# A change to a kernel

A Trainium2 kernel in raw Bass. Each change is traced through the code before it is run; then its result is given, and at the end why.

## The inputs

The reference program's inputs, by name, type and shape:

~~~text
x: float32 [32, 128, 2048]
cond_128: float32 [32, 128]
fside_S_0: float32 [128]
L0_cond_weight: float32 [128, 32, 9]
L0_cond_c_weight: float32 [128, 128]
L1_cond_W0: float32 [128, 128]
L1_cond_b0: float32 [128]
L1_cond_W1: float32 [128, 128]
L1_cond_b1: float32 [128]
L1_cond_W2: float32 [128, 8]
L1_cond_b2: float32 [8]
L1_cond_weight: float32 [8, 128, 128, 1]
L1_cond_bias_k: float32 [8, 128]
L2_cond_W0: float32 [128, 128]
L2_cond_b0: float32 [128]
L2_cond_W1: float32 [128, 128]
L2_cond_b1: float32 [128]
L2_cond_W2: float32 [128, 8]
L2_cond_b2: float32 [8]
L2_cond_weight: float32 [8, 128, 128, 1]
L2_cond_bias_k: float32 [8, 128]
L3_cond_weight: float32 [128, 32, 9]
L3_cond_c_weight: float32 [128, 128]
~~~

## The kernel

This version passes the check below. Parts that the changes do not touch are left out, as marked.

~~~python
from contextlib import ExitStack
import concourse.bass as bass
from concourse import mybir
F32 = mybir.dt.float32
F32R = mybir.dt.float32r
ALU = mybir.AluOpType
ACT = mybir.ActivationFunctionType
AX = mybir.AxisListType
N, C, L = 32, 128, 2048
G = 4
GC = C // G
TAPS, PAD = 9, 4
PH = C // GC
S = L // PH
JB = 3
SLOTS = PH * JB + PH - 1
FIRST = PH - 1
K = 8
D = 128
DMA = 16
RELAY = G * DMA
ATT = 2 * K
BIAS = 2 * G + 1
def conditioned_residual_kernel(nc, x, cond, side, conv0_w, ctx0_w, mix1, mix2, conv3_w, ctx3_w, out):
    ctx = ExitStack()
    with ctx:
        def sb(name, shape, dt=F32):
            return ctx.enter_context(nc.sbuf_tensor(name, shape, dt))
        def sem(name):
            return ctx.enter_context(nc.semaphore(name))
# ... lines 31 to 35 left out
        y_tap = sb("y_tap", [C, G, S])
        y_phase = sb("y_phase", [C, PH, S])
        y_hi = sb("y_hi", [C, PH, S], F32R)
        y_lo = sb("y_lo", [C, PH, S], F32R)
        z_phase = sb("z_phase", [C, PH, S])
# ... lines 41 to 49 left out
        mix2_wT = sb("mix2_wT", [C, K, C])
# ... lines 51 to 56 left out
        att_tab = sb("att_tab", [C, N, ATT])
        att_cur = [sb(f"att_cur{i}", [C, ATT]) for i in range(2)]
        agg = sb("agg", [C, 2, N])
        bias_tab = sb("bias_tab", [C, N + 2, BIAS])
        bias_cur = [sb(f"bias_cur{i}", [C, BIAS]) for i in range(2)]
        ident = sb("ident", [C, C])
        ones = sb("ones", [GC, C])
        o0, o1 = out_sb[0], out_sb[1]
        padded0 = o0[:, 0:GC * SLOTS].rearrange("o (c k) -> o c k", k=SLOTS)
        conv0_in = o0[:, 480:480 + GC * TAPS].rearrange("o (c k) -> o c k", k=TAPS)
        padded3 = o0[:, 768:768 + GC * SLOTS].rearrange("o (c k) -> o c k", k=SLOTS)
        conv3_in = o0[:, 1248:1248 + GC * TAPS].rearrange("o (c k) -> o c k", k=TAPS)
        side_rep = [o0[0:1, 1536:2048], z_phase[0:1, 3, :]]
        windows = [b[:, :, :].rearrange("c p s -> c (p s)")[:, 0:JB * PH * C]
                   .rearrange("o (j q m) -> o j q m", j=JB, q=PH) for b in (z_phase, z_tap)]
        z3 = z_tap[:, 3, :]
        ctx_in = [z3[:, 128 * l:128 * l + 128] for l in range(2)]
        condT = z3[:, 256:256 + N]
        cond_in = z3[0:N, 288:416]
        ctx_rep = [o1[:, 512 * l:512 * l + 512] for l in range(2)]
        side_in = sb("side_in", [1, C])[:, :]
        mlp_w = [[o1[:, 1024 + 256 * l + 128 * m:1152 + 256 * l + 128 * m] for m in range(2)] for l in range(2)]
        mlp_b = [[o1[:, 1536 + 2 * l + m:1537 + 2 * l + m] for m in range(2)] for l in range(2)]
        key_w = [o1[:, 1544 + K * l:1544 + K * l + K] for l in range(2)]
        key_b = [o1[0:1, 1560 + K * l:1560 + K * l + K] for l in range(2)]
# ... lines 82 to 90 left out
        att_inv = [soft[:, 36 + l:37 + l] for l in range(2)]
        attT_sb = sb("attT_sb", [K, 2, N])
        spread = sb("spread", [N, N, 2 * K])
        mix2_in = y_phase[:, :, :].rearrange("c p s -> c (p s)")[:, 0:K * C].rearrange("o (k i) -> o k i", i=C)
        ps = ctx.enter_context(nc.psum_tensor("ps", [C, 8, 512], F32))
        conv_w_in = [sem(f"conv_w_in{l}") for l in range(2)]
        ctx_w_in = [sem(f"ctx_w_in{l}") for l in range(2)]
        cond_arrived = sem("cond_arrived")
        side_arrived = sem("side_arrived")
        hidden_w_in = [sem(f"hidden_w_in{m}") for m in range(2)]
        hidden_b_in = sem("hidden_b_in")
        key_arrived = sem("key_arrived")
        bias_k_in = sem("bias_k_in")
        mix1_arrived = sem("mix1_arrived")
        mix2_arrived = sem("mix2_arrived")
        ident_step = sem("ident_step")
# ... lines 107 to 109 left out
        taps_hi_done = [sem(f"taps_hi_done{l}") for l in range(2)]
        taps_lo_done = [sem(f"taps_lo_done{l}") for l in range(2)]
        condT_psum = sem("condT_psum")
        condT_done = sem("condT_done")
        ctxT_psum = sem("ctxT_psum")
        ctx_rep_done = sem("ctx_rep_done")
        side_rep_done = sem("side_rep_done")
        warm = sem("warm")
        bias_psum = sem("bias_psum")
        bias_tab_done = sem("bias_tab_done")
# ... lines 120 to 129 left out
        att_tab_done = sem("att_tab_done")
# ... lines 131 to 135 left out
        mix2T_psum = sem("mix2T_psum")
        mix2T_done = sem("mix2T_done")
# ... lines 138 to 162 left out
        def wait(eng, s, value):
            if not isinstance(value, int) or value > 0:
                eng.wait_ge(s, value)
        class Step:
            def __init__(self, half, parity):
                self.half, self.parity, self.i = half, parity, 2 * half + parity
            def has(self, d):
                return not isinstance(self.half, int) or 0 <= self.i + d < N
            def early(self, d):
                return isinstance(self.half, int) and self.i + d < FILL
            def at(self, i):
                return isinstance(self.half, int) and self.i == i
            def par(self, d):
                return (self.parity + d) % 2
            def pair(self, d):
                return self.half + (self.parity + d) // 2
        FILL = 4
        LOOP = (2, (N - 4) // 2)
        def steps(eng, one):
            for i in range(2 * LOOP[0]):
                one(Step(i // 2, i % 2) if i else first)
            with eng.Fori(LOOP[0], LOOP[1]) as half:
                one(Step(half, 0))
                one(Step(half, 1))
            for i in range(2 * LOOP[1], N + 2):
                one(last_full if i == N - 1 else Step(i // 2, i % 2))
        first = Step(0, 0)
        last_full = Step((N - 1) // 2, (N - 1) % 2)
        REPEAT = ("d (g o q) -> d g q o", "d (g q o) -> d g q o")
        def window_bank(l, j):
            return (j, (4, 5, 7)[j])[l]
        def mix_banks(t):
            return (4, 5, 0, 1) if t.has(0) else (6, 7, 0, 1)
        def x_splits(b):
            return 2 * (b + G)
        @block.sync
        def _(sp):
            def count(value):
                return value if isinstance(value, int) else sp.snap(sp.to_reg(value))
            def load_x(t, d):
                b, read = count(t.i + d), count(t.i + d - 1)
                src = x[b]
                wait(sp, x_phased, read)
                sp.dma_start(x_in[t.par(d)][:, :], src).then_inc(x_loaded[t.par(d)], DMA)
            def relay_x(t, d):
                b = t.i + d
                written, read = count(b + 1), 0 if t is first and d == 0 else count(x_splits(b - 1))
                wait(sp, x_split, read)
                wait(sp, x_phased, written)
                for g in range(G):
                    sp.dma_start(x_tap[:, g, :], x_phase[GC * g:GC * g + GC, :, :])\
                      .then_inc(x0_relaid[g] if t is first and d == 0 else x_relaid, DMA)
# ... lines 215 to 233 left out
            def one(t):
# ... lines 235 to 244 left out
                if not t.has(0):
                    store(t)
            sp.dma_start(conv0_in, conv0_w).then_inc(conv_w_in[0], DMA)
            for h in range(2):
                sp.dma_start(x_in[0][:, h * L // 2:(h + 1) * L // 2], x[0, :, h * L // 2:(h + 1) * L // 2])\
                  .then_inc(x0_halves[h], DMA)
            relay_x(first, 0)
            load_x(first, 1)
            sp.dma_start(mix2_in, mix2[6].rearrange("k o i -> o k i")).then_inc(mix2_arrived, DMA)
            sp.dma_start(mix1_w[:, :, :], mix1[6].rearrange("k o i -> o k i")).then_inc(mix1_arrived, DMA)
            relay_x(first, 1)
            load_x(first, 2)
            sp.wait_ge(mix2T_psum, 2)
            steps(sp, one)
            b = N - 1
            for g in range(G):
                sp.wait_ge(out_evac, G * PH * b + PH * (g + 1))
                sp.wait_ge(out_evac_half, PH // 2 * (G + g + 1))
                sp.dma_start(out[b, GC * g:GC * g + GC, :], out_sb[b % 2][GC * g:GC * g + GC, :])\
                  .then_inc(out_stored[b % 2], DMA)
            sp.wait_ge(out_stored[0], DMA * (N // 2))
            sp.wait_ge(out_stored[1], DMA * (N // 2 - 1 + G))
        def pad_taps(eng, l, src, dst):
            eng.memset(dst, 0.0).then_inc(padded_step[l], 1)
            eng.wait_ge(conv_w_in[l], DMA)
            eng.wait_ge(padded_step[l], 1)
            eng.tensor_copy(dst[:, :, FIRST:FIRST + TAPS], src).then_inc(padded_step[l], 1)
            eng.wait_ge(ident_step, 2)
            eng.wait_ge(padded_step[l], 2)
            for g in range(G):
                r = slice(GC * g, GC * g + GC)
                eng.tensor_tensor(out=dst[r, :, FIRST + PAD], in0=dst[r, :, FIRST + PAD],
                                  in1=ident[r, GC * g:GC * g + GC], op=ALU.add).then_inc(padded_step[l], 1)
# ... lines 278 to 285 left out
        def _(pool):
            pool.memset(ident[:, :], 0.0).then_inc(ident_step, 1)
            pool.wait_ge(ident_step, 1)
            pool.affine_select(out=ident[:, :], in_=ident[:, :], compare_op=ALU.not_equal, fill=1.0, base=0,
                               pattern=[[-1, C]], channel_multiplier=1).then_inc(ident_step, 1)
            pool.memset(ones[:, :], 1.0).then_inc(ident_step, 1)
            pool.memset(bias_tab[:, :, :], 0.0).then_inc(ident_step, 1)
            for l, m in enumerate((mix1, mix2)):
                pool.dma_start(mlp_b[l][0], m[1].rearrange("(c a) -> c a", a=1)).then_inc(hidden_b_in, DMA)
                pool.dma_start(mlp_b[l][1], m[3].rearrange("(c a) -> c a", a=1)).then_inc(hidden_b_in, DMA)
            pool.wait_ge(side_arrived, DMA)
            for l in range(2):
                rep = side_rep[l].rearrange(REPEAT[l], g=G, q=PH)
                for q in range(PH):
                    pool.tensor_copy(rep[:, :, q, :], side_in.rearrange("d (g o) -> d g o", g=G))\
                        .then_inc(side_rep_done, 1)
            for l, m in enumerate((mix1, mix2)):
                pool.dma_start(key_w[l], m[4]).then_inc(key_arrived, DMA)
                pool.dma_start(key_b[l], m[5].rearrange("(a k) -> a k", a=1)).then_inc(key_arrived, DMA)
            for buf in x_hi + x_lo + z_hi + z_lo:
                pool.memset(buf[:, :, 0:S + 2:S + 1].bitcast(F32), 0.0).then_inc(halo_done, 1)
            for l, m in enumerate((mix1, mix2)):
                pool.dma_start(bias_k[l], m[7]).then_inc(bias_k_in, DMA)
            pad_taps(pool, 1, conv3_in, padded3)
            cut_windows(pool, 1, padded3)
        HALOS = 8
        @block.scalar
        def _(act):
            def phase_x(t, d):
                b = t.i + d
                act.wait_ge(x_loaded[t.par(d)], DMA * (t.pair(d) + t.par(d)))
                if t is first and d == 1:
                    for g in range(G):
                        act.wait_ge(x0_relaid[g], DMA)
                else:
                    act.wait_ge(x_relaid, RELAY * (b - 1))
                act.activation(x_phase[:, :, :], x_in[t.par(d)][:, :].rearrange("c (s p) -> c p s", p=PH),
                               ACT.Copy).then_inc(x_phased, 1)
            def high_x(t, d):
                b, p = t.i + d, t.par(d)
                act.wait_ge(x_relaid, RELAY * b)
                wait(act, conv0_done, G * (b - 1))
                act.wait_ge(x_split, x_splits(b - 1))
                act.activation(x_hi[p][:, :, 1:S + 1], x_tap[:, :, :], ACT.Copy).then_inc(x_split, 1)
            def copy_bias(t):
                wait(act, y_evac, G * (t.i - 1))
                wait(act, z_evac, 2 * (t.i - 2))
                wait(act, out_evac, G * PH * (t.i - 3))
                n = 2 * G if t.at(1) else BIAS
                act.activation(bias_cur[t.par(0)][:, 0:n], bias_tab[:, t.i, 0:n], ACT.Copy).then_inc(bias_done, 1)
            def evac_y(t, g):
                b = t.i
                if g == 0:
                    act.wait_ge(bias_done, b + 1)
                    wait(act, y_relaid, RELAY * b)
                act.wait_ge(conv0_done, G * b + g + 1)
                act.activation(y_tap[:, g, :], ps[:, g, :], ACT.Identity,
                               bias=bias_cur[t.par(0)][:, g:g + 1]).then_inc(y_evac, 1)
            def evac_z(t):
                b = t.i - 1
                act.wait_ge(bias_done, t.i + 1)
                if t.at(1):
                    act.wait_ge(mixed_first, 1)
                wait(act, z_relaid, RELAY * b)
                for h in range(2):
                    act.wait_ge(mix_done, PH * b + 2 * h + 2)
                    bank = mix_banks(t)[2 * h]
                    act.activation(z_phase[:, 2 * h:2 * h + 2, :], ps[:, bank:bank + 2, :], ACT.Identity,
                                   bias=bias_cur[t.par(0)][:, 2 * G:BIAS]).then_inc(z_evac, 1)
            def evac_out(t, groups=range(G)):
                b = t.i - 2
                act.wait_ge(bias_done, t.i + 1)
                wait(act, out_stored[t.par(0)], DMA * t.pair(-2))
                o = out_sb[t.par(0)][:, :].rearrange("c (s p) -> c p s", p=PH)
                for g in groups:
                    act.wait_ge(conv3_done, G * b + g + 1)
                    mine = PH if t.has(0) else PH // 2
                    for q in range(mine):
                        act.activation(o[GC * g:GC * g + GC, q, :], ps[GC * q:GC * q + GC, 2 + g, :], ACT.Identity,
                                       bias=bias_cur[t.par(0)][GC * q:GC * q + GC, G + g:G + g + 1])\
                           .then_inc(out_evac, PH // mine)
            def taps_high(l, j):
                hi, view = ((taps0_hi, "r g (o q) -> r g q o"), (taps3_hi, "r g (q o) -> r g q o"))[l]
                act.wait_ge(windows_done[l], j + 1)
                act.activation(hi[:, j, :, :].rearrange(view, q=PH),
                               ps[:, window_bank(l, j), :].rearrange("r (q g o) -> r g q o", q=PH, g=G), ACT.Copy)\
                   .then_inc(taps_hi_done[l], 1)
            def gelus(m):
                act.wait_ge(hidden_psum, m + 1)
                act.wait_ge(hidden_b_in, 4 * DMA)
                for l in range(2):
                    act.activation(hid[l][m], ps[:, 6, 64 + 32 * (2 * m + l):96 + 32 * (2 * m + l)], ACT.Gelu,
                                   bias=mlp_b[l][m]).then_inc(hidden_done, 1)
            def one(t):
                if t is not first:
                    copy_bias(t)
                    for g in range(G):
# ... lines 383 to 385 left out
                            high_x(t, 1)
                        if g == 1 and t.has(2):
                            phase_x(t, 2)
                        if g > 0 and t.at(1):
                            taps_high(1, g - 1)
                if t.has(-1):
                    evac_z(t)
                if t.at(N):
                    evac_out(last_full, range(G - 1, G))
                if t.has(-2):
                    evac_out(t, range(G - 1) if t is last_full else range(G))
            act.dma_start(cond_in, cond).then_inc(cond_arrived, DMA)
            act.wait_ge(ident_step, 3)
            act.activation(att_cur[0][0:1, 0:1], ones[0:1, 0:1], ACT.Gelu).then_inc(warm, 1)
            act.dma_start(mlp_w[0][0], mix1[0]).then_inc(hidden_w_in[0], DMA)
            act.dma_start(mlp_w[1][0], mix2[0]).then_inc(hidden_w_in[0], DMA)
            act.dma_start(mlp_w[0][1], mix1[2]).then_inc(hidden_w_in[1], DMA)
            act.dma_start(mlp_w[1][1], mix2[2]).then_inc(hidden_w_in[1], DMA)
            act.dma_start(ctx_in[0], ctx0_w).then_inc(ctx_w_in[0], DMA)
            act.dma_start(side_in, side.rearrange("(a c) -> a c", a=1)).then_inc(side_arrived, DMA)
            act.dma_start(ctx_in[1], ctx3_w).then_inc(ctx_w_in[1], DMA)
            for j in range(JB):
                taps_high(0, j)
            act.wait_ge(ctxT_psum, 2)
            for l in range(2):
                rep = ctx_rep[l].rearrange(REPEAT[l], g=G, q=PH)
                for q in range(PH):
                    act.activation(rep[:, :, q, :], ps[:, 7, 128 * l:128 * l + 128].rearrange("d (g o) -> d g o", g=G),
                                   ACT.Copy).then_inc(ctx_rep_done, 1)
            gelus(0)
            gelus(1)
            act.dma_start(conv3_in, conv3_w).then_inc(conv_w_in[1], DMA)
            phase_x(first, 1)
            act.wait_ge(max_done, 2)
            for l in range(2):
                act.activation(att_exp[l], ps[0:N, 6, 192 + K * l:192 + K * l + K], ACT.Exp,
                               bias=att_max[l], accum_out=att_sum[l]).then_inc(exp_done, 1)
            high_x(first, 1)
            act.wait_ge(bias_tab_done, 1)
            copy_bias(first)
            evac_y(first, 0)
            evac_y(first, 1)
            evac_y(first, 2)
            evac_y(first, 3)
            for h in range(2):
                act.wait_ge(mix2T_psum, h + 1)
                act.activation(mix2_wT[:, 4 * h:4 * h + 4, :].rearrange("i k o -> i (k o)"), ps[:, 4 + h, :],
                               ACT.Copy).then_inc(mix2T_done, 1)
            phase_x(first, 2)
            steps(act, one)
        @block.vector
        def _(dve):
            def split(done, before, hi, lo, src, high=True):
                if high:
                    dve.tensor_copy(hi, src).then_inc(done, 1)
                dve.wait_ge(done, before + 1)
                dve.tensor_tensor(out=lo, in0=src, in1=hi.bitcast(F32), op=ALU.subtract).then_inc(done, 1)
            def split_x(t, d):
                b, p = t.i + d, t.par(d)
                dve.wait_ge(x_relaid, RELAY * b)
                wait(dve, conv0_done, G * (b - 1))
                split(x_split, x_splits(b - 1), x_hi[p][:, :, 1:S + 1], x_lo[p][:, :, 1:S + 1], x_tap[:, :, :],
                      high=not t.early(d))
            def split_y(t):
                b = t.i
                dve.wait_ge(y_relaid, RELAY * (b + 1))
                wait(dve, mix_done, PH * b)
                split(y_split, 2 * b, y_hi[:, :, :], y_lo[:, :, :], y_phase[:, :, :])
            def split_z(t):
                b, p = t.i - 2, t.par(-2)
                dve.wait_ge(z_relaid, RELAY * (b + 1))
                wait(dve, conv3_done, G * (b - 1))
                split(z_split, 2 * b, z_hi[p][:, :, 1:S + 1], z_lo[p][:, :, 1:S + 1], z_tap[:, :, :])
            def mix_matrices(t):
                b, cur = t.i, att_cur[t.par(0)]
                dve.tensor_copy(cur[:, :], att_tab[:, b, :]).then_inc(cur_done, 1)
                dve.wait_ge(cur_done, b + 1)
                wait(dve, prod_done, b)
                for k in range(K):
                    for l, (w, mat, acc) in enumerate(((mix1_w, mat1, acc1), (mix2_wT, mat2T, acc2))):
                        src, dst = (acc, mat) if k % 2 else (mat, acc)
                        if k:
                            dve.wait_ge(mats_step, 2 * K * b + 2 * (k - 1) + l + 1)
                        dve.scalar_tensor_tensor(out=dst[:, :], in0=w[:, k, :], scalar=cur[:, K * l + k:K * l + k + 1],
                                                 in1=(src if k else ident)[:, :], op0=ALU.mult, op1=ALU.add)\
                           .then_inc(mats_step, 1)
            def split_product(t, d):
                b = t.i + d
                dve.wait_ge(prod_done, b + 1)
                wait(dve, mix_done, PH * b)
                split(prod_split, 2 * b, prod_hi[:, :], prod_lo[:, :], ps[:, 6, 0:C])
            def one(t):
                if t.at(1) or t.at(2):
                    split_product(t, -1)
                if t.at(1):
                    taps_low(1)
                if t.has(-2) and not t.at(N + 1):
                    split_z(t)
                if t.has(1):
# ... lines 485 to 493 left out
                    evac_half(t)
                if t.at(N):
                    split_last_z()
            def taps_low(l):
                hi, lo, view = ((taps0_hi, taps0_lo, "r g (o q) -> r g q o"),
                                (taps3_hi, taps3_lo, "r g (q o) -> r g q o"))[l]
                for j in range(JB):
                    dve.wait_ge(taps_hi_done[l], j + 1)
                    dve.tensor_tensor(out=lo[:, j, :, :].rearrange(view, q=PH),
                                      in0=ps[:, window_bank(l, j), :].rearrange("r (q g o) -> r g q o", q=PH, g=G),
                                      in1=hi[:, j, :, :].rearrange(view, q=PH).bitcast(F32), op=ALU.subtract)\
                       .then_inc(taps_lo_done[l], 1)
            def bias_table(l):
                dve.tensor_copy(bias_tab[:, 2 * l:2 * l + N, G * l:G * l + G],
                                ps[:, 7, 256 + 128 * l:384 + 128 * l].rearrange("c (g n) -> c n g", g=G))\
                   .then_inc(bias_tab_done, 1)
            pad_taps(dve, 0, conv0_in, padded0)
            cut_windows(dve, 0, padded0)
            dve.wait_ge(condT_psum, 1)
            dve.tensor_copy(condT, ps[:, 6, 0:N]).then_inc(condT_done, 1)
            for h in range(2):
                dve.wait_ge(x0_halves[h], DMA)
                half = dve.tensor_copy(x_phase[:, :, h * S // 2:(h + 1) * S // 2],
                                       x_in[0][:, h * L // 2:(h + 1) * L // 2].rearrange("c (s p) -> c p s", p=PH))
            half.then_inc(x_phased, 1)
            taps_low(0)
            dve.wait_ge(halo_done, HALOS)
            for g in range(G):
                dve.wait_ge(x0_relaid[g], DMA)
                split(x_split, 2 * g, x_hi[0][:, g, 1:S + 1], x_lo[0][:, g, 1:S + 1], x_tap[:, g, :])
            dve.wait_ge(logits_psum, 1)
            for l in range(2):
                dve.tensor_reduce(out=att_max[l], in_=ps[0:N, 6, 192 + K * l:192 + K * l + K], axis=AX.X, op=ALU.max,
                                  negate=True).then_inc(max_done, 1)
            dve.wait_ge(bias_psum, 1)
            dve.wait_ge(ident_step, 4)
            bias_table(0)
            bias_table(1)
            for l in range(2):
                dve.wait_ge(exp_done, l + 1)
                dve.reciprocal(att_inv[l], att_sum[l]).then_inc(att_step, 1)
# ... lines 535 to 538 left out
                              in0=soft[:, 16:32].rearrange("n (a k) -> n a k", a=1).to_broadcast([N, N, 2 * K]),
                              in1=ident[0:N, 0:N].rearrange("n (m a) -> n m a", a=1).to_broadcast([N, N, 2 * K]),
                              op=ALU.mult).then_inc(spread_done, 1)
            split_x(first, 1)
            dve.wait_ge(attT_psum, 1)
            dve.tensor_copy(attT_sb[:, :, :], ps[0:K, 6, 256:320].rearrange("k (l n) -> k l n", l=2))\
               .then_inc(attT_done, 1)
            dve.wait_ge(att_tab_psum, 1)
            dve.tensor_copy(att_tab[:, :, :], ps[:, 4, :].rearrange("c (n k) -> c n k", n=N)).then_inc(att_tab_done, 1)
            dve.wait_ge(agg_psum, 1)
            dve.tensor_copy(agg[:, :, :], ps[:, 6, 320:384].rearrange("c (l n) -> c l n", l=2)).then_inc(agg_done, 1)
            dve.wait_ge(mix1_arrived, DMA)
            dve.wait_ge(mix2T_done, 2)
            dve.wait_ge(mix1_arrived, DMA)
            dve.wait_ge(mix2T_done, 2)
            mix_matrices(first)
            dve.wait_ge(mixed_psum, 1)
            dve.wait_ge(att_tab_done, 1)
            dve.tensor_tensor(out=mixed_terms, in0=ps[:, 7, 0:N * K].rearrange("c (k n) -> c n k", k=K),
                              in1=att_tab[:, :, K:2 * K], op=ALU.mult).then_inc(mixed_step, 1)
            dve.wait_ge(mixed_step, 1)
            dve.tensor_reduce(out=mixed_sum, in_=mixed_terms, axis=AX.X, op=ALU.add).then_inc(mixed_step, 1)
# ... lines 561 to 568 left out
            def evac_half(t):
                b = t.i - 2
                dve.wait_ge(bias_done, t.i + 1)
                dve.wait_ge(out_stored[t.par(0)], DMA * t.pair(-2))
                o = out_sb[t.par(0)][:, :].rearrange("c (s p) -> c p s", p=PH)
                for g in range(G):
                    dve.wait_ge(conv3_done, G * b + g + 1)
                    for q in range(PH // 2, PH):
                        dve.tensor_scalar(o[GC * g:GC * g + GC, q, :], ps[GC * q:GC * q + GC, 2 + g, :],
                                          bias_cur[t.par(0)][GC * q:GC * q + GC, G + g:G + g + 1], None, ALU.add)\
                           .then_inc(out_evac_half, 1)
            def split_last_z():
                b = N - 1
                dve.wait_ge(z_relaid, RELAY * (b + 1))
                dve.wait_ge(conv3_done, G * (b - 1))
                for g in range(G):
                    split(z_split, 2 * (b + g), z_hi[b % 2][:, g, 1:S + 1], z_lo[b % 2][:, g, 1:S + 1], z_tap[:, g, :])
            steps(dve, lambda t: None if t is first else one(t))
        @block.tensor
        def _(pe):
# ... lines 589 to 596 left out
            def conv0_tile(t, g):
                b = t.i
                if t is first:
                    pe.wait_ge(x_split, 2 * (g + 1))
                elif g == 0:
                    pe.wait_ge(x_split, x_splits(b))
                    wait(pe, z_evac, 2 * (b - 1))
                if g == 2:
                    wait(pe, out_evac, G * PH * (b - 3) + 2 * PH)
                if t.at(1) or t.at(2) and g >= 2:
                    pe.wait_ge(y_evac, G * (b - 1) + g + 1)
                conv_tile(g, g, x_hi[t.par(0)], x_lo[t.par(0)], taps0_hi, taps0_lo, conv0_done)
            def mix(t):
                b = t.i - 1
                pe.wait_ge(y_split, 2 * b + 2)
                pe.wait_ge(prod_split, 2 * b + 2)
                for q in range(PH):
                    bank = mix_banks(t)[q]
                    if q == 0 and t.has(0):
                        wait(pe, out_evac, G * PH * (b - 1))
                    if q == 2 and not t.has(0):
                        pe.wait_ge(z_evac, 2 * b)
                    if q == 2 and t.has(0):
                        pe.wait_ge(y_evac, G * t.i + 2)
                    for n, (w, a) in enumerate(((prod_hi, y_hi), (prod_hi, y_lo), (prod_lo, y_hi))):
                        last = pe.matmul(ps[:, bank, :], w[:, :], a[:, q, :], start=(n == 0), stop=(n == 2))
                    last.then_inc(mix_done, 1)
            def product(t, d):
                b = t.i + d
                pe.wait_ge(mats_step, 2 * K * (b + 1))
                wait(pe, prod_split, 2 * b)
                pe.matmul(ps[:, 6, 0:C], mat1[:, :], mat2T[:, :], start=True, stop=True).then_inc(prod_done, 1)
            def conv3(t):
                b = t.i - 2
                if not t.at(N + 1):
                    pe.wait_ge(z_split, 2 * b + 2)
                for g in range(G):
                    if t.at(N + 1):
                        pe.wait_ge(z_split, 2 * (b + g + 1))
                    if g == 0 and t.has(0):
                        pe.wait_ge(y_evac, G * t.i + 4)
                    if not t.has(0):
                        pe.wait_ge(out_evac, G * PH * (b - 1) + PH * (g + 1))
                        if t.at(N + 1):
                            pe.wait_ge(out_evac_half, 2 * (g + 1))
                    if g == 2 and t.has(0):
                        pe.wait_ge(z_evac, 2 * (b + 1) + 1)
                    conv_tile(g, 2 + g, z_hi[t.par(0)], z_lo[t.par(0)], taps3_hi, taps3_lo, conv3_done)
            def one(t):
                for g in range(G):
                    if t.has(0) and t is not first:
                        conv0_tile(t, g)
                        if t.at(1) and g == 0:
                            mixed_bias()
                        if t.at(1) and g > 0:
                            tap_windows(1, g - 1)
                    if g == 1 and t.has(-1) and t.has(0):
                        product(t, -1)
                if t.at(1):
                    pe.wait_ge(taps_lo_done[1], JB)
                if t.has(-1):
                    mix(t)
                if t.at(N - 1):
                    product(t, 0)
                if t.has(-2):
                    conv3(t)
            def tap_windows(l, j):
                pe.wait_ge(windows_cut[l], PH * (j + 1))
                if l == 1 and j == 0:
                    pe.wait_ge(mix2T_done, 2)
                if l == 1 and j == 2:
                    pe.wait_ge(bias_tab_done, 3)
                for q in range(PH):
                    last = pe.transpose(ps[:, window_bank(l, j), 128 * q:128 * q + 128], windows[l][:, j, q, :],
                                        ident[:, :])
                last.then_inc(windows_done[l], 1)
            def mixed_bias():
                pe.wait_ge(agg_done, 1)
                pe.wait_ge(mix2T_done, 2)
                pe.wait_ge(bias_tab_done, 2)
                for k in range(K):
                    last = pe.matmul(ps[:, 7, N * k:N * k + N], mix2_wT[:, k, :], agg[:, 0, :], start=True, stop=True)
                last.then_inc(mixed_psum, 1)
            def conv_biases():
                pe.wait_ge(ctx_rep_done, 2 * PH)
                pe.wait_ge(side_rep_done, 2 * PH)
                for l in range(2):
                    for g in range(G):
                        o = ps[:, 7, 256 + 128 * l + N * g:256 + 128 * l + N * g + N]
                        pe.matmul(o, ctx_rep[l][:, 128 * g:128 * g + 128], condT, start=True, stop=False)
                        last = pe.matmul(o, side_rep[l][:, 128 * g:128 * g + 128], ones[0:1, 0:N], start=False,
                                         stop=True)
                last.then_inc(bias_psum, 1)
            def hidden(m):
                pe.wait_ge(hidden_w_in[m], 2 * DMA)
                if m == 0:
                    pe.wait_ge(condT_done, 1)
                else:
                    pe.wait_ge(hidden_done, 2)
                for l in range(2):
                    at = 64 + 32 * (2 * m + l)
                    last = pe.matmul(ps[:, 6, at:at + 32], mlp_w[l][m], condT if m == 0 else hid[l][0],
                                     start=True, stop=True)
                last.then_inc(hidden_psum, 1)
            def logits():
                pe.wait_ge(hidden_done, 4)
                pe.wait_ge(key_arrived, 4 * DMA)
                for l in range(2):
                    o = ps[0:N, 6, 192 + K * l:192 + K * l + K]
                    pe.matmul(o, hid[l][1], key_w[l], start=True, stop=False)
                    last = pe.matmul(o, ones[0:1, 0:N], key_b[l], start=False, stop=True)
                last.then_inc(logits_psum, 1)
            pe.wait_ge(ident_step, 3)
            pe.wait_ge(cond_arrived, DMA)
            pe.transpose(ps[:, 6, 0:N], cond_in, ident[0:N, 0:N]).then_inc(condT_psum, 1)
            for j in range(JB):
                tap_windows(0, j)
            hidden(0)
            for l in range(2):
                pe.wait_ge(ctx_w_in[l], DMA)
                pe.transpose(ps[:, 7, 128 * l:128 * l + 128], ctx_in[l], ident[:, :]).then_inc(ctxT_psum, 1)
            hidden(1)
            logits()
            conv_biases()
            pe.wait_ge(taps_lo_done[0], JB)
            for g in range(G):
                conv0_tile(first, g)
            pe.wait_ge(att_step, 4)
            for l in range(2):
                last = pe.transpose(ps[0:K, 6, 256 + N * l:256 + N * l + N], att[l], ident[0:N, 0:N])
            last.then_inc(attT_psum, 1)
            pe.wait_ge(spread_done, 1)
            pe.matmul(ps[:, 4, :], ones[0:N, :], spread[:, :, :].rearrange("n m k -> n (m k)"), start=True, stop=True)\
              .then_inc(att_tab_psum, 1)
            pe.wait_ge(attT_done, 1)
            pe.wait_ge(bias_k_in, 2 * DMA)
            for l in range(2):
                last = pe.matmul(ps[:, 6, 320 + N * l:320 + N * l + N], bias_k[l], attT_sb[:, l, :], start=True, stop=True)
            last.then_inc(agg_psum, 1)
            pe.wait_ge(mix2_arrived, DMA)
            pe.wait_ge(att_tab_done, 1)
            for h in range(2):
                for k in range(4):
                    last = pe.transpose(ps[:, 4 + h, 128 * k:128 * k + 128], mix2_in[:, 4 * h + k, :], ident[:, :])
                last.then_inc(mix2T_psum, 1)
            steps(pe, one)
_INS = ['x', 'cond_128', 'fside_S_0', 'L0_cond_weight', 'L0_cond_c_weight',
        'L1_cond_W0', 'L1_cond_b0', 'L1_cond_W1', 'L1_cond_b1', 'L1_cond_W2', 'L1_cond_b2', 'L1_cond_weight',
        'L1_cond_bias_k', 'L2_cond_W0', 'L2_cond_b0', 'L2_cond_W1', 'L2_cond_b1', 'L2_cond_W2', 'L2_cond_b2',
        'L2_cond_weight', 'L2_cond_bias_k', 'L3_cond_weight', 'L3_cond_c_weight']
def kernel(**inputs):
# ... lines 748 to 753 left out
    for name in _INS:
# ... lines 755 to 758 left out
        a[name] = nc.dram_tensor(f"in_{name}", v.shape, _mybir.dt.from_np(v.dtype), kind="ExternalInput").ap()
    out = nc.dram_tensor("out", (N, C, L), F32, kind="ExternalOutput").ap()
# ... lines 761 to 766 left out
~~~

## The check

Each version is built for the chip and then run in the instruction-level simulator with its race detector on. The run must end, and the outputs must be finite and agree with the reference within bounds. A version can fail by a data race, a semaphore race, a deadlock, NaN or inf, wrong values, a read of memory that it has not written, or a refusal by the build. The simulator fills memory that was never written with NaN and refuses most reads of bytes that still belong to an earlier tile.

## Change 1, to the kernel above

~~~diff
--- before.py
+++ after.py
@@ -66,7 +66,6 @@
         conv0_in = o0[:, 480:480 + GC * TAPS].rearrange("o (c k) -> o c k", k=TAPS)
         padded3 = o0[:, 768:768 + GC * SLOTS].rearrange("o (c k) -> o c k", k=SLOTS)
         conv3_in = o0[:, 1248:1248 + GC * TAPS].rearrange("o (c k) -> o c k", k=TAPS)
-        side_rep = [o0[0:1, 1536:2048], z_phase[0:1, 3, :]]
         windows = [b[:, :, :].rearrange("c p s -> c (p s)")[:, 0:JB * PH * C]
                    .rearrange("o (j q m) -> o j q m", j=JB, q=PH) for b in (z_phase, z_tap)]
         z3 = z_tap[:, 3, :]
@@ -74,7 +73,9 @@
         condT = z3[:, 256:256 + N]
         cond_in = z3[0:N, 288:416]
         ctx_rep = [o1[:, 512 * l:512 * l + 512] for l in range(2)]
-        side_in = sb("side_in", [1, C])[:, :]
+        side_groups = o0[0:G, 1920:1920 + GC]
+        side_steps = o0[0:GC, 1536:1536 + G * N].rearrange("o (g n) -> o g n", g=G)
+        repeat = [o0[0:GC, 1664 + C * l:1664 + C * l + C] for l in range(2)]
         mlp_w = [[o1[:, 1024 + 256 * l + 128 * m:1152 + 256 * l + 128 * m] for m in range(2)] for l in range(2)]
         mlp_b = [[o1[:, 1536 + 2 * l + m:1537 + 2 * l + m] for m in range(2)] for l in range(2)]
         key_w = [o1[:, 1544 + K * l:1544 + K * l + K] for l in range(2)]
@@ -91,15 +92,19 @@
         att_inv = [soft[:, 36 + l:37 + l] for l in range(2)]
         attT_sb = sb("attT_sb", [K, 2, N])
         spread = sb("spread", [N, N, 2 * K])
-        mix2_in = y_phase[:, :, :].rearrange("c p s -> c (p s)")[:, 0:K * C].rearrange("o (k i) -> o k i", i=C)
+        mix2_in = y_tap[:, G // 2:G, :].rearrange("o g (k i) -> o (g k) i", i=C)
         ps = ctx.enter_context(nc.psum_tensor("ps", [C, 8, 512], F32))
         conv_w_in = [sem(f"conv_w_in{l}") for l in range(2)]
         ctx_w_in = [sem(f"ctx_w_in{l}") for l in range(2)]
         cond_arrived = sem("cond_arrived")
-        side_arrived = sem("side_arrived")
+        side_in = sem("side_in")
+        repeat_done = sem("repeat_done")
+        sideT_psum = sem("sideT_psum")
+        side_steps_done = sem("side_steps_done")
         hidden_w_in = [sem(f"hidden_w_in{m}") for m in range(2)]
         hidden_b_in = sem("hidden_b_in")
-        key_arrived = sem("key_arrived")
+        key_w_in = sem("key_w_in")
+        key_b_in = sem("key_b_in")
         bias_k_in = sem("bias_k_in")
         mix1_arrived = sem("mix1_arrived")
         mix2_arrived = sem("mix2_arrived")
@@ -113,7 +118,6 @@
         condT_done = sem("condT_done")
         ctxT_psum = sem("ctxT_psum")
         ctx_rep_done = sem("ctx_rep_done")
-        side_rep_done = sem("side_rep_done")
         warm = sem("warm")
         bias_psum = sem("bias_psum")
         bias_tab_done = sem("bias_tab_done")
@@ -254,7 +258,6 @@
             sp.dma_start(mix1_w[:, :, :], mix1[6].rearrange("k o i -> o k i")).then_inc(mix1_arrived, DMA)
             relay_x(first, 1)
             load_x(first, 2)
-            sp.wait_ge(mix2T_psum, 2)
             steps(sp, one)
             b = N - 1
             for g in range(G):
@@ -289,21 +292,20 @@
             pool.affine_select(out=ident[:, :], in_=ident[:, :], compare_op=ALU.not_equal, fill=1.0, base=0,
                                pattern=[[-1, C]], channel_multiplier=1).then_inc(ident_step, 1)
             pool.memset(ones[:, :], 1.0).then_inc(ident_step, 1)
-            pool.memset(bias_tab[:, :, :], 0.0).then_inc(ident_step, 1)
             for l, m in enumerate((mix1, mix2)):
                 pool.dma_start(mlp_b[l][0], m[1].rearrange("(c a) -> c a", a=1)).then_inc(hidden_b_in, DMA)
                 pool.dma_start(mlp_b[l][1], m[3].rearrange("(c a) -> c a", a=1)).then_inc(hidden_b_in, DMA)
-            pool.wait_ge(side_arrived, DMA)
-            for l in range(2):
-                rep = side_rep[l].rearrange(REPEAT[l], g=G, q=PH)
-                for q in range(PH):
-                    pool.tensor_copy(rep[:, :, q, :], side_in.rearrange("d (g o) -> d g o", g=G))\
-                        .then_inc(side_rep_done, 1)
-            for l, m in enumerate((mix1, mix2)):
-                pool.dma_start(key_w[l], m[4]).then_inc(key_arrived, DMA)
-                pool.dma_start(key_b[l], m[5].rearrange("(a k) -> a k", a=1)).then_inc(key_arrived, DMA)
             for buf in x_hi + x_lo + z_hi + z_lo:
                 pool.memset(buf[:, :, 0:S + 2:S + 1].bitcast(F32), 0.0).then_inc(halo_done, 1)
+            pool.memset(bias_tab[:, :, :], 0.0).then_inc(ident_step, 1)
+            pool.wait_ge(ident_step, 2)
+            for l in range(2):
+                one = ident[0:GC, 0:GC]
+                one = one.rearrange("r (a o) -> r a o", a=1).to_broadcast([GC, PH, GC]) if l else \
+                    one.rearrange("r (o a) -> r o a", a=1).to_broadcast([GC, GC, PH])
+                pool.tensor_copy(repeat[l].rearrange("r (a b) -> r a b", a=(GC, PH)[l]), one).then_inc(repeat_done, 1)
+            for l, m in enumerate((mix1, mix2)):
+                pool.dma_start(key_b[l], m[5].rearrange("(a k) -> a k", a=1)).then_inc(key_b_in, DMA)
             for l, m in enumerate((mix1, mix2)):
                 pool.dma_start(bias_k[l], m[7]).then_inc(bias_k_in, DMA)
             pad_taps(pool, 1, conv3_in, padded3)
@@ -386,14 +388,18 @@
                             high_x(t, 1)
                         if g == 1 and t.has(2):
                             phase_x(t, 2)
-                        if g > 0 and t.at(1):
-                            taps_high(1, g - 1)
+                        if t.at(1) and g == 3:
+                            taps_high(1, 2)
                 if t.has(-1):
                     evac_z(t)
                 if t.at(N):
                     evac_out(last_full, range(G - 1, G))
                 if t.has(-2):
                     evac_out(t, range(G - 1) if t is last_full else range(G))
+            def mix2_transposed(h):
+                act.wait_ge(mix2T_psum, h + 1)
+                act.activation(mix2_wT[:, 4 * h:4 * h + 4, :].rearrange("i k o -> i (k o)"), ps[:, 4 + h, :],
+                               ACT.Copy).then_inc(mix2T_done, 1)
             act.dma_start(cond_in, cond).then_inc(cond_arrived, DMA)
             act.wait_ge(ident_step, 3)
             act.activation(att_cur[0][0:1, 0:1], ones[0:1, 0:1], ACT.Gelu).then_inc(warm, 1)
@@ -402,35 +408,36 @@
             act.dma_start(mlp_w[0][1], mix1[2]).then_inc(hidden_w_in[1], DMA)
             act.dma_start(mlp_w[1][1], mix2[2]).then_inc(hidden_w_in[1], DMA)
             act.dma_start(ctx_in[0], ctx0_w).then_inc(ctx_w_in[0], DMA)
-            act.dma_start(side_in, side.rearrange("(a c) -> a c", a=1)).then_inc(side_arrived, DMA)
             act.dma_start(ctx_in[1], ctx3_w).then_inc(ctx_w_in[1], DMA)
+            act.dma_start(side_groups, side.rearrange("(g o) -> g o", g=G)).then_inc(side_in, DMA)
+            for l, m in enumerate((mix1, mix2)):
+                act.dma_start(key_w[l], m[4]).then_inc(key_w_in, DMA)
+            act.dma_start(conv3_in, conv3_w).then_inc(conv_w_in[1], DMA)
             for j in range(JB):
                 taps_high(0, j)
+            gelus(0)
             act.wait_ge(ctxT_psum, 2)
             for l in range(2):
                 rep = ctx_rep[l].rearrange(REPEAT[l], g=G, q=PH)
                 for q in range(PH):
                     act.activation(rep[:, :, q, :], ps[:, 7, 128 * l:128 * l + 128].rearrange("d (g o) -> d g o", g=G),
                                    ACT.Copy).then_inc(ctx_rep_done, 1)
-            gelus(0)
             gelus(1)
-            act.dma_start(conv3_in, conv3_w).then_inc(conv_w_in[1], DMA)
-            phase_x(first, 1)
             act.wait_ge(max_done, 2)
             for l in range(2):
                 act.activation(att_exp[l], ps[0:N, 6, 192 + K * l:192 + K * l + K], ACT.Exp,
                                bias=att_max[l], accum_out=att_sum[l]).then_inc(exp_done, 1)
-            high_x(first, 1)
+            phase_x(first, 1)
             act.wait_ge(bias_tab_done, 1)
             copy_bias(first)
             evac_y(first, 0)
-            evac_y(first, 1)
-            evac_y(first, 2)
-            evac_y(first, 3)
-            for h in range(2):
-                act.wait_ge(mix2T_psum, h + 1)
-                act.activation(mix2_wT[:, 4 * h:4 * h + 4, :].rearrange("i k o -> i (k o)"), ps[:, 4 + h, :],
-                               ACT.Copy).then_inc(mix2T_done, 1)
+            mix2_transposed(0)
+            high_x(first, 1)
+            mix2_transposed(1)
+            for g in range(1, G):
+                evac_y(first, g)
+            taps_high(1, 0)
+            taps_high(1, 1)
             phase_x(first, 2)
             steps(act, one)
         @block.vector
@@ -478,7 +485,7 @@
                 if t.at(1) or t.at(2):
                     split_product(t, -1)
                 if t.at(1):
-                    taps_low(1)
+                    taps_low(1, 2)
                 if t.has(-2) and not t.at(N + 1):
                     split_z(t)
                 if t.has(1):
@@ -494,15 +501,14 @@
                     evac_half(t)
                 if t.at(N):
                     split_last_z()
-            def taps_low(l):
+            def taps_low(l, j):
                 hi, lo, view = ((taps0_hi, taps0_lo, "r g (o q) -> r g q o"),
                                 (taps3_hi, taps3_lo, "r g (q o) -> r g q o"))[l]
-                for j in range(JB):
-                    dve.wait_ge(taps_hi_done[l], j + 1)
-                    dve.tensor_tensor(out=lo[:, j, :, :].rearrange(view, q=PH),
-                                      in0=ps[:, window_bank(l, j), :].rearrange("r (q g o) -> r g q o", q=PH, g=G),
-                                      in1=hi[:, j, :, :].rearrange(view, q=PH).bitcast(F32), op=ALU.subtract)\
-                       .then_inc(taps_lo_done[l], 1)
+                dve.wait_ge(taps_hi_done[l], j + 1)
+                dve.tensor_tensor(out=lo[:, j, :, :].rearrange(view, q=PH),
+                                  in0=ps[:, window_bank(l, j), :].rearrange("r (q g o) -> r g q o", q=PH, g=G),
+                                  in1=hi[:, j, :, :].rearrange(view, q=PH).bitcast(F32), op=ALU.subtract)\
+                   .then_inc(taps_lo_done[l], 1)
             def bias_table(l):
                 dve.tensor_copy(bias_tab[:, 2 * l:2 * l + N, G * l:G * l + G],
                                 ps[:, 7, 256 + 128 * l:384 + 128 * l].rearrange("c (g n) -> c n g", g=G))\
@@ -516,19 +522,23 @@
                 half = dve.tensor_copy(x_phase[:, :, h * S // 2:(h + 1) * S // 2],
                                        x_in[0][:, h * L // 2:(h + 1) * L // 2].rearrange("c (s p) -> c p s", p=PH))
             half.then_inc(x_phased, 1)
-            taps_low(0)
+            for j in range(JB):
+                taps_low(0, j)
             dve.wait_ge(halo_done, HALOS)
-            for g in range(G):
+            def split_x0(g):
                 dve.wait_ge(x0_relaid[g], DMA)
                 split(x_split, 2 * g, x_hi[0][:, g, 1:S + 1], x_lo[0][:, g, 1:S + 1], x_tap[:, g, :])
+            split_x0(0)
+            split_x0(1)
             dve.wait_ge(logits_psum, 1)
             for l in range(2):
                 dve.tensor_reduce(out=att_max[l], in_=ps[0:N, 6, 192 + K * l:192 + K * l + K], axis=AX.X, op=ALU.max,
                                   negate=True).then_inc(max_done, 1)
-            dve.wait_ge(bias_psum, 1)
-            dve.wait_ge(ident_step, 4)
-            bias_table(0)
-            bias_table(1)
+            split_x0(2)
+            dve.wait_ge(sideT_psum, 1)
+            dve.tensor_copy(side_steps, ps[0:GC, 6, 448:448 + G].rearrange("o (g a) -> o g a", a=1)
+                            .to_broadcast([GC, G, N])).then_inc(side_steps_done, 1)
+            split_x0(3)
             for l in range(2):
                 dve.wait_ge(exp_done, l + 1)
                 dve.reciprocal(att_inv[l], att_sum[l]).then_inc(att_step, 1)
@@ -539,19 +549,23 @@
                               in0=soft[:, 16:32].rearrange("n (a k) -> n a k", a=1).to_broadcast([N, N, 2 * K]),
                               in1=ident[0:N, 0:N].rearrange("n (m a) -> n m a", a=1).to_broadcast([N, N, 2 * K]),
                               op=ALU.mult).then_inc(spread_done, 1)
-            split_x(first, 1)
+            dve.wait_ge(bias_psum, 1)
+            dve.wait_ge(ident_step, 4)
+            bias_table(0)
+            bias_table(1)
             dve.wait_ge(attT_psum, 1)
             dve.tensor_copy(attT_sb[:, :, :], ps[0:K, 6, 256:320].rearrange("k (l n) -> k l n", l=2))\
                .then_inc(attT_done, 1)
             dve.wait_ge(att_tab_psum, 1)
-            dve.tensor_copy(att_tab[:, :, :], ps[:, 4, :].rearrange("c (n k) -> c n k", n=N)).then_inc(att_tab_done, 1)
+            dve.tensor_copy(att_tab[:, :, :], ps[:, 5, :].rearrange("c (n k) -> c n k", n=N)).then_inc(att_tab_done, 1)
+            split_x(first, 1)
             dve.wait_ge(agg_psum, 1)
             dve.tensor_copy(agg[:, :, :], ps[:, 6, 320:384].rearrange("c (l n) -> c l n", l=2)).then_inc(agg_done, 1)
             dve.wait_ge(mix1_arrived, DMA)
             dve.wait_ge(mix2T_done, 2)
-            dve.wait_ge(mix1_arrived, DMA)
-            dve.wait_ge(mix2T_done, 2)
             mix_matrices(first)
+            taps_low(1, 0)
+            taps_low(1, 1)
             dve.wait_ge(mixed_psum, 1)
             dve.wait_ge(att_tab_done, 1)
             dve.tensor_tensor(out=mixed_terms, in0=ps[:, 7, 0:N * K].rearrange("c (k n) -> c n k", k=K),
@@ -646,18 +660,20 @@
                 for g in range(G):
                     if t.has(0) and t is not first:
                         conv0_tile(t, g)
-                        if t.at(1) and g == 0:
+                        if t.at(1) and g == 1:
                             mixed_bias()
-                        if t.at(1) and g > 0:
-                            tap_windows(1, g - 1)
+                        if t.at(1) and g == 3:
+                            tap_windows(1, 2)
                     if g == 1 and t.has(-1) and t.has(0):
                         product(t, -1)
                 if t.at(1):
-                    pe.wait_ge(taps_lo_done[1], JB)
+                    pe.wait_ge(taps_lo_done[1], 2)
                 if t.has(-1):
                     mix(t)
                 if t.at(N - 1):
                     product(t, 0)
+                if t.at(2):
+                    pe.wait_ge(taps_lo_done[1], JB)
                 if t.has(-2):
                     conv3(t)
             def tap_windows(l, j):
@@ -670,6 +686,13 @@
                     last = pe.transpose(ps[:, window_bank(l, j), 128 * q:128 * q + 128], windows[l][:, j, q, :],
                                         ident[:, :])
                 last.then_inc(windows_done[l], 1)
+            def mix2_transposes(h):
+                pe.wait_ge(mix2_arrived, DMA)
+                if h == 1:
+                    pe.wait_ge(att_tab_done, 1)
+                for k in range(4):
+                    last = pe.transpose(ps[:, 4 + h, 128 * k:128 * k + 128], mix2_in[:, 4 * h + k, :], ident[:, :])
+                last.then_inc(mix2T_psum, 1)
             def mixed_bias():
                 pe.wait_ge(agg_done, 1)
                 pe.wait_ge(mix2T_done, 2)
@@ -679,13 +702,15 @@
                 last.then_inc(mixed_psum, 1)
             def conv_biases():
                 pe.wait_ge(ctx_rep_done, 2 * PH)
-                pe.wait_ge(side_rep_done, 2 * PH)
+                pe.wait_ge(repeat_done, 2)
+                pe.wait_ge(side_steps_done, 1)
                 for l in range(2):
+                    pe.matmul(ps[:, 7, 256 + 128 * l:384 + 128 * l], repeat[l],
+                              side_steps.rearrange("o g n -> o (g n)"), start=True, stop=False)
                     for g in range(G):
                         o = ps[:, 7, 256 + 128 * l + N * g:256 + 128 * l + N * g + N]
-                        pe.matmul(o, ctx_rep[l][:, 128 * g:128 * g + 128], condT, start=True, stop=False)
-                        last = pe.matmul(o, side_rep[l][:, 128 * g:128 * g + 128], ones[0:1, 0:N], start=False,
-                                         stop=True)
+                        last = pe.matmul(o, ctx_rep[l][:, 128 * g:128 * g + 128], condT, start=False,
+                                         stop=(g == G - 1))
                 last.then_inc(bias_psum, 1)
             def hidden(m):
                 pe.wait_ge(hidden_w_in[m], 2 * DMA)
@@ -700,7 +725,8 @@
                 last.then_inc(hidden_psum, 1)
             def logits():
                 pe.wait_ge(hidden_done, 4)
-                pe.wait_ge(key_arrived, 4 * DMA)
+                pe.wait_ge(key_w_in, 2 * DMA)
+                pe.wait_ge(key_b_in, 2 * DMA)
                 for l in range(2):
                     o = ps[0:N, 6, 192 + K * l:192 + K * l + K]
                     pe.matmul(o, hid[l][1], key_w[l], start=True, stop=False)
@@ -711,34 +737,36 @@
             pe.transpose(ps[:, 6, 0:N], cond_in, ident[0:N, 0:N]).then_inc(condT_psum, 1)
             for j in range(JB):
                 tap_windows(0, j)
+            pe.wait_ge(side_in, DMA)
+            pe.transpose(ps[0:GC, 6, 448:448 + G], side_groups, ident[0:G, 0:G]).then_inc(sideT_psum, 1)
             hidden(0)
             for l in range(2):
                 pe.wait_ge(ctx_w_in[l], DMA)
                 pe.transpose(ps[:, 7, 128 * l:128 * l + 128], ctx_in[l], ident[:, :]).then_inc(ctxT_psum, 1)
             hidden(1)
             logits()
+            pe.wait_ge(taps_lo_done[0], JB)
+            conv0_tile(first, 0)
+            conv0_tile(first, 1)
             conv_biases()
-            pe.wait_ge(taps_lo_done[0], JB)
-            for g in range(G):
-                conv0_tile(first, g)
             pe.wait_ge(att_step, 4)
             for l in range(2):
                 last = pe.transpose(ps[0:K, 6, 256 + N * l:256 + N * l + N], att[l], ident[0:N, 0:N])
             last.then_inc(attT_psum, 1)
             pe.wait_ge(spread_done, 1)
-            pe.matmul(ps[:, 4, :], ones[0:N, :], spread[:, :, :].rearrange("n m k -> n (m k)"), start=True, stop=True)\
+            pe.matmul(ps[:, 5, :], ones[0:N, :], spread[:, :, :].rearrange("n m k -> n (m k)"), start=True, stop=True)\
               .then_inc(att_tab_psum, 1)
+            mix2_transposes(0)
+            conv0_tile(first, 2)
+            mix2_transposes(1)
             pe.wait_ge(attT_done, 1)
             pe.wait_ge(bias_k_in, 2 * DMA)
             for l in range(2):
                 last = pe.matmul(ps[:, 6, 320 + N * l:320 + N * l + N], bias_k[l], attT_sb[:, l, :], start=True, stop=True)
             last.then_inc(agg_psum, 1)
-            pe.wait_ge(mix2_arrived, DMA)
-            pe.wait_ge(att_tab_done, 1)
-            for h in range(2):
-                for k in range(4):
-                    last = pe.transpose(ps[:, 4 + h, 128 * k:128 * k + 128], mix2_in[:, 4 * h + k, :], ident[:, :])
-                last.then_inc(mix2T_psum, 1)
+            conv0_tile(first, 3)
+            tap_windows(1, 0)
+            tap_windows(1, 1)
             steps(pe, one)
 _INS = ['x', 'cond_128', 'fside_S_0', 'L0_cond_weight', 'L0_cond_c_weight',
         'L1_cond_W0', 'L1_cond_b0', 'L1_cond_W1', 'L1_cond_b1', 'L1_cond_W2', 'L1_cond_b2', 'L1_cond_weight',
~~~

### Trace

1. The hunks in order.
- Views: `side_rep` and the tensor `side_in` go. In `o0`: `side_steps` [0:32, 1536:1664], `repeat[0]` 1664:1792, `repeat[1]` 1792:1920, `side_groups` [0:4, 1920:1952].
- `mix2_in` moves from `y_phase` to `y_tap[:, 2:4, :]`. New semaphores: `side_in`, `repeat_done`, `sideT_psum`, `side_steps_done`, `key_w_in`, `key_b_in`.
- `side_rep_done` goes.
- SP: `sp.wait_ge(mix2T_psum, 2)` goes.
- Pool: the `bias_tab` memset moves behind the halo memsets; `repeat` is built from `ident`; `key_w` leaves this queue.
- ACT `one`: only `taps_high(1, 2)` remains, at g == 3; new `mix2_transposed`.
- ACT prologue: new DMAs, `gelus(0)` earlier, `evac_y` interleaved, `taps_high(1, 0)` and `(1, 1)` added.
- DVE: `taps_low` per j, `split_x0`, the `side_steps` copy from bank 6, `bias_table` later, `att_tab` from bank 5.
- PE `one`: `mixed_bias` at g == 1, `tap_windows(1, 2)` at g == 3, new `taps_lo_done[1]` waits.
- PE: `mix2_transposes`, `conv_biases` rebuilt, `logits` waits, prologue reordered.

2. Shapes and arithmetic. `side_groups` [4, 32] transposed with `ident[0:4, 0:4]` gives [32, 4] at bank 6, columns 448:452, which no other bank 6 view uses. `side_steps[o, g, n] = side[32g + o]`. `repeat[0]` as "r (a b)" with a = 32 is ident[r, o] at column (o q); `repeat[1]` with a = 4 is at (q o). Both match `REPEAT[l]`. The matmul is [32, 128] by [32, 128] into 128 columns. With `start=True` first and four `start=False` matmuls on columns just written, the sums add. The l = 1 start clears bank bits only after group 0 is complete. The new `o0` views do not overlap the older ones: `conv3_in` ends at 1248 + 288 = 1536. GpSimd touches SBUF only, behind `pool.wait_ge(ident_step, 2)`.

3. `mix2_in` in `y_tap[:, 2:4]`: 2 × 512 = 1024 = K × C. h = 0 reads k 0..3, which is g = 2; h = 1 reads g = 3. Can `evac_y` overwrite them early? ACT runs `mix2_transposed(1)` with `act.wait_ge(mix2T_psum, 2)` before `evac_y(first, 1..3)`, so both writes follow the transposes. `y_phase` no longer holds `mix2_in`, so the removed SP wait guarded nothing that remains. `relay_y` is left out.

4. Cycle search in the prologue. PE `conv0_tile(first, 1)` needs x_split 4, from `split_x0(1)`, which waits on no later PE work. `conv_biases` needs `side_steps_done`: DVE passes `logits_psum`, `split_x0(2)`, `sideT_psum`, all raised earlier. `att_step` 4 needs `exp_done`, which needs `max_done` 2. `mix2_transposes(1)` needs `att_tab_done`, which needs `bias_psum`, `attT_psum`, `att_tab_psum`, all earlier on PE. DVE `split_x(first, 1)` waits x_split ≥ 9: eight from `split_x0`, one from ACT `high_x(first, 1)`. That follows `mix2_transposed(0)` (mix2T_psum 1) and `evac_y(first, 0)` (bias_tab_done 1), neither behind `split_x`. `tap_windows(1, 0)` needs mix2T_done 2, which ACT gives after `high_x`. No cycle forms here.

5. Banks 4 and 5, prologue. `mix2_transposes(0)` now writes bank 4 without `att_tab_done`; `att_tab` has left bank 4, and `window_bank(0, j)` is 0..2, so bank 4 had no reader. Bank 5 is read by the `att_tab` copy and rewritten at h == 1 behind `pe.wait_ge(att_tab_done, 1)`. `tap_windows(1, 0)` waits mix2T_done 2, which covers ACT's reads of both banks before the window writes. In step 1 `mix` writes 4 and 5 behind `taps_lo_done[1] ≥ 2`, which follows `taps_hi_done[1]` 2. These reuses are ordered.

6. Bank 7 after the prologue. `mixed_bias` waits bias_tab_done 2. `tap_windows(1, 2)` waits bias_tab_done 3; its third increment is in left-out lines after the `mixed_terms` read. In DVE step 1, `split_product(t, -1)` needs prod_done 1, raised at g == 1, before `taps_low(1, 2)`. `conv3` first runs at t = 2, behind `taps_lo_done[1] ≥ 3`. The printed waits agree.

7. Bank 7 in the prologue. `conv_biases` writes 256:512 after ctx_rep_done 8, so ACT's reads of 0:256 are over. `bias_table` reads behind `bias_psum`. Nothing new overlaps.

8. Bank 6, the `side_steps` copy. DVE reads `ps[0:32, 6, 448:452]` after the two `att_max` reduces and `split_x0(2)`. ACT passes `act.wait_ge(max_done, 2)` and reads `ps[0:32, 6, 192:208]` in the two Exp activations. DVE waits `exp_done` only after `split_x0(3)`, and ACT never waits `side_steps_done`. So a ScalarE read and a VectorE read of bank 6, partitions 0 to 31, are unordered. The Trainium skill, "PSUM — Partial Sum Buffer", states that two engines on one bank and quadrant collide, read against read included, whatever the columns. In the old order DVE went from the reduces to bank 7 and then to `exp_done`, so this pair is new.

9. Bank 6, the new transpose. PE writes `ps[0:32, 6, 448:452]` after `tap_windows(0, 2)` with only `side_in` awaited. DVE's `tensor_copy(condT, ps[:, 6, 0:N])` reads the same bank. Does PE know it has ended? `condT_done` is awaited inside `hidden(0)`, after the transpose. `windows_cut[0]` comes from `cut_windows(dve, 0, ...)`, which precedes the condT copy on DVE. `side_in` comes from an ACT DMA with no tie to DVE. A TensorE write and a VectorE read of bank 6, quadrant 0, are therefore unordered. The old first write after the cond transpose was `hidden(0)`, behind `condT_done`. The bytes differ, and timing may separate the two.

10. Bank 6, later. The agg matmuls write 320:384 behind `attT_done`, which follows DVE's earlier bank 6 reads and, through `exp_done`, ACT's. `product` in step 1 follows `mixed_bias`, which waits `agg_done`. Ordered.

11. Semaphores. `ident_step`: the fourth increment now sits eight memsets later; the waits at 2, 3 and 4 count the same writes. `bias_tab_done ≥ 1` before `copy_bias(first)`, which copies `bias_tab[:, 0, 0:9]`: `bias_table(1)` writes rows 2..33, so row 0 is untouched by it. `key_w_in` and `key_b_in` are each awaited at the full 32. `copy_bias` at t = 1 reads row 1, columns 0:8, also outside rows 2..33.

12. Step 1 conv tiles. `conv0_tile` at t.at(1) waits `y_evac ≥ g + 1` per bank, so the later evacuations are respected. ACT's `taps_high(1, 2)` at g == 3 needs PE's g == 3 windows, which of the evacuations need only the prologue's. `repeat` and `side_steps` in `o0` are read long before `evac_out` at t = 2 rewrites `out_sb[0]`, through the conv3_done chain. The body of `conv_tile` is left out.

13. Weighing. Shapes, values and counts hold, and no cycle was found. Two new pairs share bank 6, quadrant 0, with no order: first the side transpose against the condT copy (step 9), then the `side_steps` copy against the Exp reads (step 8). Neither shares bytes, so a detector that works by address, or by actual overlap in time, could let both through; the Trainium skill does not say how the simulator judges this. The missing order holds on every schedule, so the forecast is a PSUM bank conflict reported as a data race, most likely at the side transpose.

Verdict before the run: it fails with a data race (chance of passing: 36 in 100).

### Result

The version failed with a data race.

~~~text
PsumBankConflict: PSUM bank conflict (core 0): PE WRITE(ps) and the earlier DVE READ(ps) both use PSUM bank 6, partitions 0-31, and nothing orders them: the earlier instruction is DVE instruction #19 and engine PE is only synchronized with DVE instructions through #18.
Prior Instruction I-1112 : DVE TensorCopy wait:S[condT_psum]>=1 out=[dt.float32@z_tap_set+1792:[[2048, 128], [1, 32]]] in=[dt.float32@ps_set+3072:[[4096, 128], [1, 32]]]  update:S[condT_done]++1
Current Instruction I-1892 :  PE Matmult wait:S[side_in]>=16 out=[dt.float32@ps_set+3520:[[4096, 32], [1, 4]]] in=[dt.float32@ident_set:[[128, 4], [1, 4]], dt.float32@out_sb0_set+1920:[[2048, 4], [1, 32]]] start_tensor_calc=True stop_tensor_calc=True is_transpose=True tile_size=(32, 32) tile_position=(0, 0)  update:S[sideT_psum]++1
~~~

## Trying a fix

Step 9 found it: I-1892 awaits only `side_in`, while PE knows DVE through #18 and the `condT` copy I-1112 is #19. PE needs `condT_done` first. Step 8 names the same slip between the `side_steps` copy and Exp; that copy must precede the `max_done` increments.

~~~diff
--- before.py
+++ after.py
@@ -532,11 +532,11 @@
             split_x0(1)
             dve.wait_ge(logits_psum, 1)
+            dve.wait_ge(sideT_psum, 1)
+            dve.tensor_copy(side_steps, ps[0:GC, 6, 448:448 + G].rearrange("o (g a) -> o g a", a=1)
+                            .to_broadcast([GC, G, N])).then_inc(side_steps_done, 1)
             for l in range(2):
                 dve.tensor_reduce(out=att_max[l], in_=ps[0:N, 6, 192 + K * l:192 + K * l + K], axis=AX.X, op=ALU.max,
                                   negate=True).then_inc(max_done, 1)
             split_x0(2)
-            dve.wait_ge(sideT_psum, 1)
-            dve.tensor_copy(side_steps, ps[0:GC, 6, 448:448 + G].rearrange("o (g a) -> o g a", a=1)
-                            .to_broadcast([GC, G, N])).then_inc(side_steps_done, 1)
             split_x0(3)
             for l in range(2):
@@ -739,4 +739,5 @@
                 tap_windows(0, j)
             pe.wait_ge(side_in, DMA)
+            pe.wait_ge(condT_done, 1)
             pe.transpose(ps[0:GC, 6, 448:448 + G], side_groups, ident[0:G, 0:G]).then_inc(sideT_psum, 1)
             hidden(0)
~~~

The transpose now follows the `condT` copy, which needs nothing from later PE work. With the `side_steps` copy after `logits_psum` and before the reduces, PE's bank 6 writes and ACT's Gelu reads are over, and `max_done` orders the Exp reads behind it. Counts do not change and no cycle appears. The remaining risk is a further fault that the first one hid, perhaps in left-out lines or in the rebuilt `conv_biases` accumulation. Chance of passing: 80 in 100.

The patched version passed the check.

The run confirms that the version with both orderings ends in agreement; not run on a chip. It cures the fault: PE waits for the reader itself. The forecast's "PE's bank 6 writes" are over only as far as `logits()`; the `attT`, `agg` and `product` writes come later, the first behind `att_step`. The try's "must precede" is too strict: behind the `exp_done` waits the `side_steps` copy would be ordered against the Exp reads as well. Given up: the side transpose can no longer overlap the `condT` copy, and the reduces follow the `side_steps` copy. Moving that copy was not tested alone.

## Why change 1 failed

The rule comes from the Trainium skill, "PSUM — Partial Sum Buffer": two engines that access one bank and quadrant at the same time collide even at disjoint columns. Before the change `hidden(0)` was PE's next write to bank 6 after the `cond_in` transpose, and its own `pe.wait_ge(condT_done, 1)` protected the copy.

On a chip, an overlap in time would raise `PSUM_COLLISION` and could corrupt `condT`, by that page; not run.

The trace in hindsight. Step 9 decided it. Step 2's "which no other bank 6 view uses" is false: at t = N `mix_banks` gives bank 6 and `mix` writes all 512 of its columns. The `side_steps` copy is over by then, since `conv_biases` waits for `side_steps_done`, so the failure does not come from there. Step 3 says "`y_phase` no longer holds `mix2_in`, so the removed SP wait guarded nothing that remains", which rested on the left-out `relay_y`. Step 6 rested on left-out lines for the third `bias_tab_done` increment; step 12 on `conv_tile`. The message settles step 13's doubt: the simulator judges by bank, partition range and order, not by bytes. Step 8's pair was not reported: the failing run's message names a write against a read, so whether the simulator also reports two reads is not shown. The patched version orders that pair through `max_done`.

To carry over. When a change adds or moves an access to a PSUM bank already in use, list every other engine's access to that bank and quadrant, reads included and whatever the columns, and check that each one is ordered before or after it. The wait that covers an earlier access must stand before the new instruction and not in the next helper.
